# A change to a kernel

A Trainium2 kernel in Tile. Each change is traced through the code before it is run; then its result is given, and at the end why.

## The inputs

From the reference program:

~~~python
kernel_name = 'mk_macaron_d1_jaxref_r8_fc1be9'
def setup_inputs(seed: int=0):
    np.random.seed(seed)
    _w = jnp.asarray
    def _L0_attn_setup():
        import jax, jax.numpy as jnp
        import numpy as np
        import math
        D_MODEL = 128
        N_HEADS = 16
        D_HEAD = D_MODEL // N_HEADS
        BLOCK = 256
        ROPE_BASE = 10000.0
        B, N = (2, 256)
        HEAD_TYPES = np.arange(N_HEADS) % 4
        PI_BITS = (HEAD_TYPES >> 1 & 1).astype(np.float32)
        E_BITS = (HEAD_TYPES & 1).astype(np.float32)
        def _rotate(t, cos, sin):
            t1 = t[..., 0::2]
            t2 = t[..., 1::2]
            r1 = t1 * cos - t2 * sin
            r2 = t1 * sin + t2 * cos
            return jnp.stack([r1, r2], axis=-1).reshape(t.shape)
        key = jax.random.key(seed)
        k1, k2, k3 = jax.random.split(key, 3)
        x = jax.random.normal(k1, (B, N, D_MODEL), dtype=jnp.float32)
        w_qkv = jax.random.normal(k2, (D_MODEL, 3 * D_MODEL), dtype=jnp.float32) * D_MODEL ** (-0.5)
        w_o = jax.random.normal(k3, (D_MODEL, D_MODEL), dtype=jnp.float32) * D_MODEL ** (-0.5)
        log_xi = jnp.full((N_HEADS,), math.log(BLOCK / 8.0), dtype=jnp.float32)
        return {'x': x, 'w_qkv': w_qkv, 'w_o': w_o, 'log_xi': log_xi}
    _L0_attn_in = _L0_attn_setup()
    def _L0_ffn_setup():
        import jax, jax.numpy as jnp
        import numpy as np
        D_MODEL = 128
        D_FF = 512
        NUM_EXPERTS = 8
        TOP_K = 2
        BATCH = 4
        SEQ = 256
        key = jax.random.key(seed)
        ks = jax.random.split(key, 8)
        s = 0.02
        x = jax.random.normal(ks[0], (BATCH, SEQ, D_MODEL), dtype=jnp.float32)
        router_w = jax.random.normal(ks[1], (D_MODEL, NUM_EXPERTS), dtype=jnp.float32) * s
        router_b = jnp.zeros((NUM_EXPERTS,), dtype=jnp.float32)
        W1 = jax.random.normal(ks[2], (NUM_EXPERTS, D_MODEL, D_FF), dtype=jnp.float32) * s
        b1 = jnp.zeros((NUM_EXPERTS, D_FF), dtype=jnp.float32)
        W2 = jax.random.normal(ks[3], (NUM_EXPERTS, D_FF, D_MODEL), dtype=jnp.float32) * s
        b2 = jnp.zeros((NUM_EXPERTS, D_MODEL), dtype=jnp.float32)
        return {'x': x, 'router_w': router_w, 'router_b': router_b, 'W1': W1, 'b1': b1, 'W2': W2, 'b2': b2}
    _L0_ffn_in = _L0_ffn_setup()
    _d = {'L0_attn_x': _L0_attn_in['x'], 'L0_attn_w_qkv': _L0_attn_in['w_qkv'], 'L0_attn_w_o': _L0_attn_in['w_o'], 'L0_attn_log_xi': _L0_attn_in['log_xi'], 'L0_ffn_router_w': _L0_ffn_in['router_w'], 'L0_ffn_router_b': _L0_ffn_in['router_b'], 'L0_ffn_W1': _L0_ffn_in['W1'], 'L0_ffn_b1': _L0_ffn_in['b1'], 'L0_ffn_W2': _L0_ffn_in['W2'], 'L0_ffn_b2': _L0_ffn_in['b2']}
    _x0 = _d['L0_attn_x']
    _d['L0_attn_x'] = jax.random.normal(jax.random.fold_in(jax.random.key(seed), 1), (8, 512, 128), dtype=_x0.dtype)
    del _x0
    return _d
~~~

## The kernel

This version passes the check below. Parts that the changes do not touch are left out, as marked.

~~~python
from collections import deque
from contextlib import ExitStack, contextmanager
from functools import partial
import concourse.bass as bass
import concourse.tile as tile
from concourse import mybir
from concourse.bass import ts
from concourse.masks import make_causal_mask, make_identity, make_lower_triangular
from concourse._compat import with_exitstack
FP = mybir.dt.float32
BF = mybir.dt.bfloat16
I32 = mybir.dt.int32
AF = mybir.ActivationFunctionType
ALU = mybir.AluOpType
AX = mybir.AxisListType
PSUM = bass.MemoryType.PSUM
SP = mybir.EngineType.SP
P = 128
B, N, D = 8, 512, 128
T = N // P
H, DH = 16, 8
G = H // 4
SLOT = 32
E, FF = 8, 512
C = FF // P
LN_EPS = 1e-5
MASKED = -1e30
COL_POS = 8
COL_MAX = 9
SUM_LIMIT = 2.0**60
W_LIMIT = 1e15
LARGEST = 3.4e38
ROOMS = [(2, 384), (3, 512), (3, 512)]
CAP = max(cap for _, cap in ROOMS)
CT = CAP // P
STOP = object()
def common_constants(nc, const, aps, names):
    w = {}
    rw_sb = const.tile([P, E], FP, name=f"rw_{names}")
    nc.scalar.dma_start(rw_sb, aps["router_w"])
    rb_sb = const.tile([P, E], FP, name=f"rb_{names}")
    nc.scalar.dma_start(rb_sb, aps["router_b"].partition_broadcast(P))
    b1_sb = const.tile([E * C, P], FP, name=f"b1_{names}")
    nc.scalar.dma_start(b1_sb, aps["b1"].rearrange("e (c p) -> (e c) p", p=P))
    b2_sb = const.tile([E, D], FP, name=f"b2_{names}")
    nc.scalar.dma_start(b2_sb, aps["b2"])
    w1_sb = const.tile([P, E, FF], FP, name=f"w1_{names}")
    w2_sb = const.tile([P, E, C, D], FP, name=f"w2_{names}")
# ... lines 49 to 51 left out
    wqkv_sb = const.tile([P, 3 * D], FP, name=f"wqkv_{names}")
    nc.scalar.dma_start(wqkv_sb, aps["w_qkv"])
    wo_sb = const.tile([P, D], FP, name=f"wo_{names}")
    nc.scalar.dma_start(wo_sb, aps["w_o"])
    rope_sb = const.tile([P, 2, T, DH], FP, name=f"rope_{names}")
    nc.scalar.dma_start(rope_sb, aps["rope"])
    pos_sb = const.tile([P, T], FP, name=f"pos_{names}")
    nc.scalar.dma_start(pos_sb, aps["pos"])
    xi_sb = const.tile([P, H], FP, name=f"xi_{names}")
    nc.scalar.dma_start(xi_sb, aps["log_xi"].partition_broadcast(P))
    ident = const.tile([P, P], FP, name=f"ident_{names}")
    make_identity(nc, ident)
    sel = const.tile([E, E, P], FP, name=f"sel_{names}")
# ... lines 65 to 69 left out
    before = const.tile([P, E, E], FP, name=f"before_{names}")
# ... lines 71 to 75 left out
    neg_half = const.tile([P, T], FP, name=f"neg_half_{names}")
    nc.gpsimd.memset(neg_half, -0.5)
    nc.scalar.activation(xi_sb, xi_sb, AF.Exp)
    decay = const.tile([P, H], FP, name=f"decay_{names}")
# ... lines 80 to 87 left out
class General:
    def __init__(self, tc, ctx, aps, names, nb):
        self.tc, self.nc, self.names, self.nb = tc, tc.nc, names, nb
        nc = self.nc
        def pool(name, bufs, **kw):
            return ctx.enter_context(tc.tile_pool(name=f"{name}_{names}", bufs=bufs, **kw))
# ... lines 94 to 106 left out
        b1T = const.tile([P, E * C], FP, name=f"b1T_{names}")
        b1_ps = self.ps_t.tile([P, 512], FP, tag="tr", name=f"b1ps_{names}")
# ... lines 109 to 111 left out
        self.causal = const.tile([P, P], FP, name=f"causal_{names}")
        make_causal_mask(nc, self.causal, mask_val=MASKED)
        self.causal_T = const.tile([P, P], FP, name=f"causalT_{names}")
        make_lower_triangular(nc, self.causal_T, val=MASKED, diag=False)
        self.qpads, self.kpads, self.vpads = [], [], []
        for i in range(nb):
            q_ = const.tile([P, T, H, SLOT], FP, name=f"qpad_{i}_{names}")
            k_ = const.tile([P, T, H, SLOT], FP, name=f"kpad_{i}_{names}")
            v_ = const.tile([P, T, H, SLOT], FP, name=f"vpad_{i}_{names}")
# ... lines 121 to 132 left out
    def layernorm_T(self, xt, key):
        nc, small = self.nc, self.small
        stats = small.tile([P, T, 6], FP, tag="stats", name=f"stats_{key}")
        mv = small.tile([P, T, 2], FP, tag="mv", name=f"mv_{key}")
# ... lines 137 to 140 left out
        var = small.tile([P, T], FP, tag="var", name=f"var_{key}")
        nc.vector.tensor_scalar(var, mv[:, :, 1], LN_EPS, None, ALU.add)
        rstd = small.tile([P, T], FP, tag="rstd", name=f"rstd_{key}")
        nc.gpsimd.tensor_tensor(rstd, var, self.neg_half, ALU.pow)
        xn = self.p2.tile([P, T, D], FP, tag="xn", name=f"xn_{key}")
# ... lines 146 to 150 left out
        tp = self.ps_t.tile([P, N], FP, tag="tr", name=f"xnT_ps_{key}")
        for t in range(T):
            nc.tensor.transpose(tp[:, ts(t, P)], xn[:, t, :], self.ident)
        xnT = self.p2.tile([P, N], FP, tag="xnT", name=f"xnT_{key}")
        nc.vector.tensor_copy(xnT, tp)
        return xnT
    def router(self, xnT, key):
        nc, small = self.nc, self.small
        lp = self.ps_t.tile([P, 512], FP, tag="tr", name=f"lg_ps_{key}")
# ... lines 160 to 163 left out
        lg = small.tile([P, T, E], FP, tag="lg", name=f"lg_{key}")
# ... lines 165 to 170 left out
        gt = small.tile([P, T, E, E], FP, tag="gt", name=f"gt_{key}")
        eq = small.tile([P, T, E, E], FP, tag="eq", name=f"eq_{key}")
# ... lines 173 to 178 left out
        rank = small.tile([P, T, E], FP, tag="rank", name=f"rank_{key}")
        nc.vector.tensor_reduce(rank, gt, AX.X, ALU.add)
        top = small.tile([P, T], FP, tag="top", name=f"top_{key}")
        nc.vector.tensor_reduce(top, lg, AX.X, ALU.max)
        ex = small.tile([P, T, E], FP, tag="ex", name=f"ex_{key}")
# ... lines 184 to 188 left out
        tot = small.tile([P, T], FP, tag="tot", name=f"tot_{key}")
        nc.vector.tensor_reduce(tot, ex, AX.X, ALU.add)
        nc.vector.reciprocal(tot, tot)
        gates = small.tile([P, T, E], FP, tag="gates", name=f"gates_{key}")
# ... lines 193 to 195 left out
        gp = self.ps_t.tile([P, N], FP, tag="tr", name=f"gT_ps_{key}")
        for t in range(T):
            nc.tensor.transpose(gp[:E, ts(t, P)], gates[:, t, :], self.ident)
        gT = self.p2.tile([E, N], FP, tag="gT", name=f"gT_{key}")
        nc.vector.tensor_copy(gT, gp[:E, :])
        return gT
    def ffn(self, xt, dst, key):
# ... lines 203 to 205 left out
        bp = self.ps_t.tile([P, N], FP, tag="tr", name=f"b2_ps_{key}")
        nc.tensor.matmul(bp, self.b2_sb, gT, start=True, stop=True)
        acc = self.p2.tile([P, N], FP, tag="acc", name=f"acc_{key}")
        nc.scalar.copy(acc, bp)
        def up(e):
            h = self.p2.tile([P, C, N], FP, tag="h", name=f"h_{key}_{e}")
            for cc in range(C // 2):
                z = self.ps_big.tile([P, 2, N], FP, tag="big", name=f"z_{key}_{e}_{cc}")
# ... lines 214 to 228 left out
        def down(e, h):
            gbp = self.ps_t.tile([P, N], FP, tag="tr", name=f"gb_ps_{key}_{e}")
            nc.tensor.matmul(gbp, self.sel[:, e, :], gT, start=True, stop=True)
            gb = self.p3.tile([P, N], FP, tag="gb", name=f"gb_{key}_{e}")
            nc.scalar.copy(gb, gbp)
            y = self.ps_y.tile([P, N], FP, tag="y", name=f"y_{key}_{e}")
# ... lines 235 to 238 left out
            yg = self.p2.tile([P, N], FP, tag="yg", name=f"yg_{key}_{e}")
# ... lines 240 to 246 left out
        op = self.ps_t.tile([P, T, D], FP, tag="tr", name=f"accT_ps_{key}")
# ... lines 248 to 250 left out
    def qkv_slots(self, xt, key, i):
# ... lines 252 to 254 left out
        qkv = self.p2.tile([P, T, 3 * D], FP, tag="qkv", name=f"qkv_{key}")
        for t in range(T):
            pp = self.ps_t.tile([P, 512], FP, tag="tr", name=f"qkv_ps_{key}_{t}")
# ... lines 258 to 267 left out
        r = [self.p1.tile(shape, FP, tag=f"r{j}", name=f"r{j}_{key}") for j in range(4)]
# ... lines 269 to 280 left out
    def slots_T(self, pad, g, dst_name, tag, copy):
        tp = self.ps_t.tile([P, N], FP, tag="tr", name=f"{dst_name}_ps")
        for t in range(T):
            self.nc.tensor.transpose(
                tp[:, ts(t, P)],
                pad[:, t, 4 * g : 4 * g + 4, :].rearrange("p h s -> p (h s)"),
                self.ident,
            )
        dst = self.p2.tile([P, N], FP, tag=tag, name=dst_name)
        copy(dst, tp)
        return dst
    def scores_shifted(self, key, g, i, o):
# ... lines 293 to 296 left out
        for qt in range(T):
            n = (qt + 1) * P
            for pr in range(2):
                s = self.ps_big.tile([P, 2, N], FP, tag="big", name=f"s_{key}_{g}_{qt}_{pr}")
# ... lines 301 to 316 left out
        for kt in range(T):
            n = N - kt * P
            for pr in range(2):
                st = self.ps_big.tile(
# ... lines 321 to 332 left out
                ee = self.p3.tile([P, 2, N], FP, tag="ee", name=f"ee_{key}_{g}_{kt}_{pr}")
# ... lines 334 to 341 left out
    def attention(self, xt, dst, key, i):
        nc = self.nc
        self.qkv_slots(xt, key, i)
        o_tok = self.p2.tile([P, T, D], FP, tag="o_tok", name=f"o_tok_{key}")
        for g in range(G):
            o = self.ps_o.tile([P, N], FP, tag="o", name=f"o_{key}_{g}")
            self.scores_shifted(key, g, i, o)
            oT = self.p2.tile([P, N], FP, tag="oT", name=f"oT_{key}_{g}")
            nc.scalar.copy(oT, o)
            op = self.ps_t.tile([P, T, 4, SLOT], FP, tag="tr", name=f"otok_ps_{key}_{g}")
# ... lines 352 to 355 left out
            rec = self.small.tile([P, T, 4], FP, tag="rec", name=f"rec_{key}_{g}")
# ... lines 357 to 361 left out
        tp = self.ps_t.tile([P, N], FP, tag="tr", name=f"aT_ps_{key}")
        for t in range(T):
            nc.tensor.transpose(tp[:, ts(t, P)], o_tok[:, t, :], self.ident)
        aT = self.p2.tile([P, N], FP, tag="oT", name=f"aT_{key}")
        nc.scalar.copy(aT, tp)
        pp = self.ps_t.tile([P, T, D], FP, tag="tr", name=f"proj_ps_{key}")
# ... lines 368 to 372 left out
def general_path(tc, aps):
    with ExitStack() as ctx:
        s = General(tc, ctx, aps, "gen", 1)
        nc = tc.nc
        with tc.For_i(0, B, 1) as b:
            xt = s.xp.tile([P, T, D], FP, tag="x", name="x_gen")
            nc.sync.dma_start(xt, aps["x"][bass.ds(b, 1)].rearrange("o (t p) d -> p (o t) d", p=P))
            x1 = s.xo.tile([P, T, D], FP, tag="x1", name="x1_gen")
            s.ffn(xt, x1, "gf")
            x2 = s.xo.tile([P, T, D], FP, tag="x2", name="x2_gen")
            s.attention(x1, x2, "ga", 0)
            x3 = s.xo.tile([P, T, D], FP, tag="x3", name="x3_gen")
# ... lines 385 to 389 left out
    def __init__(self, seqs, cap, key, xs, ys):
        self.seqs, self.cap, self.key, self.xs, self.ys = seqs, cap, key, xs, ys
        self.ct = cap // P
        self.parts = [(t, min(3 if cap > 4 * P else 4, self.ct - t))
                      for t in range(0, self.ct, 3 if cap > 4 * P else 4)]
        self.placed = 0
        self.pieces = E * (len(self.parts) * (1 + C) + self.ct) + 1
class InTurn:
    def __init__(self, main):
        self.main = main
    def __getattr__(self, name):
        op = getattr(self.main.nc.gpsimd, name)
        def call(*args, **kw):
            ins = op(*args, **kw)
            self.main.in_turn(ins.ins)
            if name == "indirect_dma_start":
                self.main.behind_mark(ins.ins)
            return ins
        return call
class Main:
    def __init__(self, tc, ctx, aps):
        self.tc, self.nc, self.aps = tc, tc.nc, aps
        nc = self.nc
        def pool(name, bufs, **kw):
            return ctx.enter_context(tc.tile_pool(name=name, bufs=bufs, **kw))
# ... lines 415 to 423 left out
        self.jobs, self.mark = deque(), None
        self.adds, self.unit = deque(), 0
        const = self.const
        self.x = [const.tile([P, T, D], FP, name=f"x_{b}") for b in range(B)]
        def load(name, shape, src, engine=nc.sync):
            t = const.tile(shape, FP, name=name)
            engine.dma_start(t, src)
            return t
# ... lines 432 to 434 left out
        zeros = self.zeros = const.tile([P, CT, D], FP, name="zeros")
# ... lines 436 to 442 left out
        self.w1_sb = const.tile([P, E, FF], FP, name="w1_sb")
        self.w2_sb = const.tile([P, E, C, D], FP, name="w2_sb")
        self.b2_sb = const.tile([P, E, D], FP, name="b2_sb")
# ... lines 446 to 460 left out
        self.ident = ident = const.tile([P, P], FP, name="ident")
        make_identity(nc, ident)
        self.before = before = const.tile([P, E, E], FP, name="before")
# ... lines 464 to 468 left out
        self.neg_half = const.tile([P, T], FP, name="neg_half")
        nc.gpsimd.memset(self.neg_half, -0.5)
        self.earlier = const.tile([P, P], BF, name="earlier")
# ... lines 472 to 476 left out
        self.keep = const.tile([P, P], FP, name="keep")
# ... lines 478 to 482 left out
        self.ones = const.tile([P, P], BF, name="ones")
        nc.gpsimd.memset(self.ones, 1.0)
        self.ones_f = const.tile([P, 1], FP, name="ones_f")
        nc.gpsimd.memset(self.ones_f, 1.0)
        self.number = const.tile([P, E], FP, name="number")
# ... lines 488 to 491 left out
        self.counts = const.tile([1, 6, E], FP, name="counts")
        self.recs = const.tile([P, B, G, T, 4], FP, name="recs")
        self.ops, self.o_tok, self.normal, self.whole = {}, {}, {}, {}
    @contextmanager
    def banks(self, *pools):
        self.phase += 1
        with ExitStack() as ctx:
            for name, bufs in pools:
                setattr(self, f"ps_{name}", ctx.enter_context(
                    self.tc.tile_pool(name=f"ps_{name}_{self.phase}", bufs=bufs, space=PSUM)
                ))
            yield
    def in_turn(self, ins, scatter=False):
        last, scatters = self.turn
        for before in [last] if scatter else [last, *scatters]:
            if before is not None:
                self.tc.add_manual_dep(
                    ins, before.name,
                    mybir.DependencyInfo(
                        mybir.DependencyClass.NoSync, mybir.DependencyReason.DATA
                    ),
                    reason="order of the program",
                )
        self.turn = (last, [*scatters, ins]) if scatter else (ins, [])
    def behind_mark(self, ins):
        if self.mark is not None:
            self.tc.add_manual_dep(
                ins, self.mark.name,
                mybir.DependencyInfo(mybir.DependencyClass.Sync, mybir.DependencyReason.DATA),
                reason="transfers kept apart",
            )
    def transfer(self, second=False):
        if self.jobs and (
            not second or len(self.jobs) > 4 or any(urgent for urgent, _ in self.jobs)
        ):
            self.jobs.popleft()[1]()
    def additions(self):
        while self.adds and self.adds[0][0] <= self.unit:
            self.adds.popleft()[1]()
    def bank(self, shape, name):
        return self.ps_m.tile(shape, FP, tag="m", name=name)
    def bias_columns(self):
        nc = self.nc
        self.b1T = self.const.tile([P, E * C], FP, name="b1T")
        b1_ps = self.bank([P, 512], "b1_ps")
        nc.tensor.transpose(b1_ps[:, : E * C], self.b1_sb, self.ident[: E * C, : E * C])
        nc.vector.tensor_copy(self.b1T, b1_ps[:, : E * C])
    def load_x(self, *seqs):
        for b in seqs:
            self.nc.sync.dma_start(self.x[b], self.aps["x"][b].rearrange("(t p) d -> p t d", p=P))
    def clear(self, i):
        cap = ROOMS[i][1]
        self.nc.sync.dma_start(
            self.xs[i][: E * cap, :].rearrange("(p e r) d -> p e r d", p=P, e=E),
            self.zeros[:, : cap // P].unsqueeze(1).to_broadcast([P, E, cap // P, D]),
        )
    def slots(self):
        const = self.const
        self.qpad = const.tile([P, T, H, SLOT], FP, name="qpad")
        self.kpad = const.tile([P, T, H, SLOT], FP, name="kpad")
        self.vpads = [const.tile([P, T, H, SLOT], FP, name=f"vpad_{i}") for i in range(2)]
        for t_ in (self.qpad, self.kpad, *self.vpads):
            self.nc.scalar.copy(
                t_.rearrange("p t h s -> p (t h s)"),
                self.zeros[:, 0, 0:1].to_broadcast([P, T * H * SLOT]),
            )
    def attention_constants(self):
        nc, const = self.nc, self.const
        pos_sb, xi_sb = self.pos_sb, self.xi_sb
        nc.scalar.activation(xi_sb, xi_sb, AF.Exp)
        decay = const.tile([P, H], FP, name="decay")
        nc.vector.reciprocal(decay, xi_sb)
        nc.vector.memset(decay.rearrange("p (a two) -> p a two", two=2)[:, :, 0], 0.0)
        ndp = const.tile([P, T, H], FP, name="ndp")
        for t in range(T):
            nc.vector.tensor_scalar(
                ndp[:, t, :], decay, pos_sb[:, t : t + 1], -1.0, ALU.mult, ALU.mult
            )
        for t in range(T):
            self.pool.tensor_copy(self.qpad[:, t, :, COL_POS], decay)
        self.pool.tensor_copy(self.qpad[:, :, :, COL_MAX], ndp)
        nc.vector.tensor_copy(
            self.kpad[:, :, :, COL_POS], pos_sb.unsqueeze(2).to_broadcast([P, T, H])
        )
        self.pool.memset(self.kpad[:, :, :, COL_MAX], 1.0)
        for v_ in self.vpads:
            self.pool.memset(v_[:, :, :, DH], 1.0)
    def layernorm(self, xt, key):
        nc, small = self.nc, self.small
        stats = small.tile([P, T, 6], FP, tag="stats", name=f"stats_{key}")
        mv = small.tile([P, T, 2], FP, tag="mv", bufs=3, name=f"mv_{key}")
# ... lines 583 to 587 left out
        var = small.tile([P, T], FP, tag="var", name=f"var_{key}")
        nc.vector.tensor_scalar(var, mv[:, :, 1], LN_EPS, None, ALU.add)
        rstd = small.tile([P, T], FP, tag="rstd", bufs=3, name=f"rstd_{key}")
        self.pool.tensor_tensor(rstd, var, self.neg_half, ALU.pow)
        yield
        xn = self.p3.tile([P, T, D], FP, tag="xn", name=f"xn_{key}")
        for t in range(T):
# ... lines 595 to 597 left out
            )
        yield
        return xn
    def normalise(self, b):
        self.normal[b] = yield from self.layernorm(self.x[b], f"n{b}")
    def transposed(self, xn, key, copy):
        nc = self.nc
        tp = self.bank([P, N], f"xnT_ps_{key}")
        for t in range(T):
            nc.tensor.transpose(tp[:, ts(t, P)], xn[:, t, :], self.ident)
        xnT = self.p2.tile([P, N], FP, tag="xnT", name=f"xnT_{key}")
        copy(xnT, tp)
        return xnT
    def open_group(self, seqs, cap, i, key):
        const = self.const
        g = Group(seqs, cap, key, self.xs[i], self.ys[i])
        assert len(seqs) <= ROOMS[i][0] and cap <= ROOMS[i][1]
        g.to = const.tile([P, len(g.seqs), T, 2], I32, name=f"to_{key}")
        g.back = const.tile([P, len(g.seqs), T, 2], I32, name=f"back_{key}")
        g.gates = const.tile([P, len(g.seqs), T, 2], FP, name=f"gates_{key}")
        g.seen = const.tile([P, E], BF, name=f"seen_{key}")
        return g
    def route(self, g, i, urgent=False):
# ... lines 621 to 623 left out
        if b in self.normal:
            xn = self.normal.pop(b)
        else:
            xn = yield from self.layernorm(self.x[b], key)
        xnT = self.transposed(xn, key, nc.vector.tensor_copy)
        yield
        lp = self.bank([P, 512], f"lg_ps_{key}")
        for t in range(T):
# ... lines 632 to 634 left out
        lg = small.tile([P, T, E], FP, tag="lg", name=f"lg_{key}")
# ... lines 636 to 641 left out
        gt = small.tile([P, T, E, E], FP, tag="gt", name=f"gt_{key}")
        eq = small.tile([P, T, E, E], FP, tag="eq", name=f"eq_{key}")
# ... lines 644 to 649 left out
        rank = small.tile([P, T, E], FP, tag="rank", name=f"rank_{key}")
        yield
        nc.vector.tensor_reduce(rank, gt, AX.X, ALU.add)
        mask = small.tile([P, T, E], BF, tag="mask", name=f"mask_{key}")
# ... lines 654 to 664 left out
        if i > 0:
            nc.tensor.matmul(
                pos, self.ones, g.seen.unsqueeze(1).to_broadcast([P, T, E]),
                start=False, stop=True,
            )
        posb = small.tile([P, T, E], FP, tag="posb", name=f"posb_{key}")
# ... lines 671 to 674 left out
        sm = small.tile([P, T, 2, E], FP, tag="sm", name=f"sm_{key}")
# ... lines 676 to 680 left out
        nc.vector.tensor_scalar(g.back[:, i], g.to[:, i], E * g.cap - 1, None, ALU.min)
        def scatter(t, r):
            ins = nc.gpsimd.indirect_dma_start(
                out=g.xs[:, :],
                out_offset=bass.IndirectOffsetOnAxis(ap=g.to[:, i, t, r : r + 1], axis=0),
                in_=xn[:, t, :], in_offset=None,
            ).ins
            tc.declare_no_dep(ins, group=f"xs_{g.key}", reason="no row has two tokens")
            tc.add_to_no_dep_group(f"xs_{g.key}", ins)
            self.in_turn(ins, scatter=True)
            self.behind_mark(ins)
            g.placed += 1
        for t in range(T):
            for r in range(2):
                self.jobs.append((urgent, partial(scatter, t, r)))
        with nc.allow_low_precision(reason="counts of at most 32, exact in bf16"):
# ... lines 697 to 699 left out
            else:
                more = small.tile([P, E], BF, tag="more", name=f"more_{key}")
                nc.vector.tensor_reduce(more, by_e, AX.X, ALU.add)
                nc.vector.tensor_tensor(g.seen, g.seen, more, ALU.add)
        yield
        top = small.tile([P, T], FP, tag="top", name=f"top_{key}")
        nc.vector.tensor_reduce(top, lg, AX.X, ALU.max)
        ex = small.tile([P, T, E], FP, tag="ex", name=f"ex_{key}")
# ... lines 708 to 710 left out
        nc.scalar.activation(ex, ex, AF.Exp)
        yield
        nc.vector.scalar_tensor_tensor(ex, rank, 1.0, ex, ALU.is_equal, ALU.mult)
        e2 = small.tile([P, T], FP, tag="e2", name=f"e2_{key}")
        nc.vector.tensor_reduce(e2, ex, AX.X, ALU.max)
        tot = small.tile([P, T], FP, tag="tot", name=f"tot_{key}")
        nc.vector.tensor_scalar(tot, e2, 1.0, 2.0, ALU.add, ALU.mult)
        nc.vector.reciprocal(g.gates[:, i, :, 0], tot)
        nc.vector.tensor_tensor(g.gates[:, i, :, 1], g.gates[:, i, :, 0], e2, ALU.mult)
        yield
    def close_group(self, g, k):
        assert g.placed == 2 * T * len(g.seqs)
        nc = self.nc
        cp = self.bank([P, 512], f"cnt_ps_{g.key}")
        nc.tensor.matmul(cp[:1, :E], self.ones[:, 0:1], g.seen, start=True, stop=True)
        nc.vector.tensor_scalar(self.counts[:, k], cp[:1, :E], -float(g.cap), None, ALU.add)
    def experts(self, g):
        nc = self.nc
        key = g.key
        def fetch(e):
            xb = self.fp.tile([P, CT, D], FP, tag="xb", bufs=4, name=f"xb_{key}_{e}")
            nc.sync.dma_start(
                xb[:, : g.ct], g.xs[: E * g.cap, :].rearrange("(t p e) d -> e p t d", p=P, e=E)[e]
            )
            return xb
        def up(e, xb):
            xT = self.fp.tile([P, CAP], FP, tag="xT", name=f"xT_{key}_{e}")
            h = self.fp.tile([P, C, CAP], FP, tag="h", name=f"h_{key}_{e}")
            def turn(t0, nt):
                n0, n = t0 * P, nt * P
                tp = self.bank([P, N], f"xbT_ps_{key}_{e}_{t0}")
                for t in range(nt):
                    nc.tensor.transpose(tp[:, ts(t, P)], xb[:, t0 + t, :], self.ident)
                if self.evac == "act":
                    nc.scalar.copy(xT[:, n0 : n0 + n], tp[:, :n])
                else:
                    nc.vector.tensor_copy(xT[:, n0 : n0 + n], tp[:, :n])
# ... lines 748 to 765 left out
        def down(e, h):
            ys = self.fp.tile([P, CT, D], FP, tag="ysb", name=f"ysb_{key}_{e}")
# ... lines 768 to 812 left out
    def combine(self, g, i, dst=None, urgent=False, ahead=False):
        nc = self.nc
        b = g.seqs[i]
        x = self.x[b]
        self.whole[b] = False
        def add(t, yts):
            for r in range(2):
                nc.vector.scalar_tensor_tensor(
                    x[:, t, :], yts[r], g.gates[:, i, t, r : r + 1], x[:, t, :],
                    ALU.mult, ALU.add,
                )
            if t == T - 1:
                self.whole[b] = True
                if dst is not None:
                    nc.sync.dma_start(dst[b].rearrange("(t p) d -> p t d", p=P), x)
        yts = {}
        def gather(t, r):
            yt = self.yp.tile([P, D], FP, tag=f"yt{r}", name=f"yt_{g.key}_{b}_{t}_{r}")
            self.pool.indirect_dma_start(
                out=yt[:, :], out_offset=None, in_=g.ys[:, :],
                in_offset=bass.IndirectOffsetOnAxis(
                    ap=g.back[:, i, t, r : r + 1], axis=0
                ),
            )
            yts[t, r] = yt
            if r == 1:
                self.adds.append((self.unit + 2, partial(add, t, [yts[t, 0], yts[t, 1]])))
        new = [(urgent, partial(gather, t, r)) for t in range(T) for r in range(2)]
        if ahead:
            self.jobs.extendleft(reversed(new))
        else:
            self.jobs.extend(new)
        yield
    def project(self, b):
        nc = self.nc
        vpad = self.vpads[b % 2]
        key = f"a{b}"
        assert self.whole[b], b
        xn = yield from self.layernorm(self.x[b], key)
        xnT = self.transposed(xn, key, nc.vector.tensor_copy)
        yield
        qkv = self.p1.tile([P, T, 3 * D], FP, tag="qkv", name=f"qkv_{key}")
        for t in range(T):
            pp = self.bank([P, 512], f"qkv_ps_{key}_{t}")
            nc.tensor.matmul(
                pp[:, : 3 * D], xnT[:, ts(t, P)], self.wqkv_sb, start=True, stop=True
            )
            nc.scalar.copy(qkv[:, t, :], pp[:, : 3 * D])
            if t % 2:
                yield
        half = qkv[:, :, : 2 * D].rearrange("p t (a f) -> p t a f", f=32)
        t1 = half[:, :, :, 16:32:2]
        t2 = half[:, :, :, 17:32:2]
        shape = [P, T, 2 * G, DH]
        cos = self.rope_sb[:, 0].unsqueeze(2).to_broadcast(shape)
        sin = self.rope_sb[:, 1].unsqueeze(2).to_broadcast(shape)
        r = [self.p1.tile(shape, FP, tag=f"r{j}", name=f"r{j}_{key}") for j in range(4)]
        self.pool.tensor_tensor(r[0], t1, cos, ALU.mult)
        self.pool.tensor_tensor(r[1], t2, sin, ALU.mult)
        self.pool.tensor_tensor(r[2], t1, sin, ALU.mult)
        yield
        self.pool.tensor_tensor(r[3], t2, cos, ALU.mult)
        self.pool.tensor_tensor(t1, r[0], r[1], ALU.subtract)
        self.pool.tensor_tensor(t2, r[2], r[3], ALU.add)
        heads = qkv.rearrange("p t (s h d) -> p t s h d", s=3, d=DH)
        nc.vector.tensor_copy(vpad[:, :, :, :DH], heads[:, :, 2])
        yield
        nc.vector.tensor_scalar(
            self.qpad[:, :, :, :DH], heads[:, :, 0], float(DH) ** -0.5, None, ALU.mult
        )
        nc.vector.tensor_copy(self.kpad[:, :, :, :DH], heads[:, :, 1])
        yield
    def operands(self, b, g):
        for pad, name, copy in (
            (self.qpad, "qT", self.nc.vector.tensor_copy), (self.kpad, "kT", self.nc.scalar.copy)
        ):
            tp = self.bank([P, N], f"{name}_ps_{b}_{g}")
            for t in range(T):
                self.nc.tensor.transpose(
                    tp[:, ts(t, P)],
                    pad[:, t, 4 * g : 4 * g + 4, :].rearrange("p h s -> p (h s)"),
                    self.ident,
                )
            dst = self.p2.tile([P, N], FP, tag=name, name=f"{name}_{b}_{g}")
            copy(dst, tp)
            self.ops[b, g, name] = dst
            yield
    STEPS = [[(0, 0)], [(1, 0)], [(2, 0), (3, 256)]]
    def scores(self, b, g, s):
# ... lines 902 to 905 left out
        st = self.ps_st.tile([P, 4, N], FP, tag="st", name=f"st_{b}_{g}_{s}")
# ... lines 907 to 913 left out
        ee = self.p2.tile([P, 4, N], FP, tag="ee", name=f"ee_{b}_{g}_{s}")
# ... lines 915 to 918 left out
    def causal(self, s, ee, pr):
        parts = self.STEPS[s]
        d = ee.rearrange("p h (a c) -> p h a c", c=256)[:, 2 * pr : 2 * pr + 2, : len(parts), :P]
        ins = self.nc.vector.tensor_tensor(
            d, d,
            self.keep.unsqueeze(1).unsqueeze(1).to_broadcast([P, 2, len(parts), P]), ALU.min,
        )
        self.mark = ins.ins
    def values(self, b, g, s, ee):
        if s == 0:
            self.o = self.ps_o.tile([P, N], FP, tag="o", name=f"o_{b}_{g}")
# ... lines 930 to 939 left out
        oT = self.p2.tile([P, N], FP, tag="oT", name=f"oT_{b}_{g}")
        self.nc.scalar.copy(oT, self.o)
        return oT
    def outputs(self, b, g, oT):
        nc = self.nc
        if g == 0:
            self.o_tok[b] = self.p2.tile([P, T, D], FP, tag="o_tok", name=f"o_tok_{b}")
# ... lines 947 to 957 left out
    def finish(self, b):
        nc = self.nc
        tp = self.bank([P, N], f"aT_ps_{b}")
        for t in range(T):
            nc.tensor.transpose(tp[:, ts(t, P)], self.o_tok[b][:, t, :], self.ident)
        aT = self.p2.tile([P, N], FP, tag="oT", name=f"aT_{b}")
        nc.scalar.copy(aT, tp)
        yield
        pp = self.bank([P, T, D], f"proj_ps_{b}")
        for t in range(T):
            nc.tensor.matmul(
                pp[:, t, :], aT[:, ts(t, P)], self.wo_sb, start=True, stop=True
            )
        nc.vector.tensor_tensor(self.x[b], pp, self.x[b], ALU.add)
        yield
    def verdict(self, bad):
        nc = self.nc
        nr = B * G * T * 4
        flat = self.recs.rearrange("p b g t h -> p (b g t h)")
        spare = self.p1.tile([P, T * 3 * D], FP, tag="qkv", name="spare")
        okay, wok = spare[:, : nr + 3 * D], spare[:, nr + 3 * D : nr + 6 * D]
        nc.vector.tensor_scalar(okay[:, :nr], flat, 1.0 / SUM_LIMIT, None, ALU.is_ge)
        nc.vector.scalar_tensor_tensor(
            okay[:, :nr], flat, SUM_LIMIT, okay[:, :nr], ALU.is_le, ALU.mult
        )
        nc.vector.tensor_scalar(wok, self.wqkv_sb, -W_LIMIT, None, ALU.is_ge)
        nc.vector.scalar_tensor_tensor(
            okay[:, nr:], self.wqkv_sb, W_LIMIT, wok, ALU.is_le, ALU.mult
        )
        cnt = self.const.tile([P, 1], FP, name="okay_cnt")
        nc.vector.tensor_reduce(cnt, okay, AX.X, ALU.add)
        cp = self.bank([P, 512], "okay_ps")
        nc.tensor.matmul(cp[:1, :1], cnt, self.ones_f, start=True, stop=True)
        over = self.const.tile([1, 1], FP, name="over")
        nc.vector.tensor_reduce(
            over, self.counts.rearrange("o k e -> o (k e)"), AX.X, ALU.max
        )
        nc.vector.tensor_scalar(over, over, 0.5, None, ALU.is_gt)
        nc.vector.scalar_tensor_tensor(
            bad, cp[:1, :1], float(P * (nr + 3 * D)) - 0.5, over, ALU.is_lt, ALU.max
        )
@with_exitstack
# ... lines 1000 to 1015 left out
):
# ... lines 1017 to 1021 left out
    flags = ctx.enter_context(tc.tile_pool(name="flags", bufs=1))
    bad = flags.tile([1, 1], I32, name="bad")
    def run(*streams):
        for s in streams:
            for _ in s:
                pass
    def weave(*streams):
        steps = sorted(
            (a + (b - a) * (j + 0.5) / n, k)
            for k, (_, n, a, b) in enumerate(streams) for j in range(n)
        )
        for _, k in steps:
            next(streams[k][0], None)
        run(*(st[0] for st in streams))
    def take(stream, n):
        for _ in range(n):
            if next(stream, STOP) is STOP:
                return
            yield
    def chain(*streams):
        for s in streams:
            yield from s
    with ExitStack() as main:
# ... lines 1045 to 1048 left out
        }))
        f0 = m.open_group([0, 1], 384, 0, "f0")
        f1 = m.open_group([2, 3, 4], 512, 1, "f1")
        f2 = m.open_group([5, 6, 7], 512, 2, "f2")
        g0 = m.open_group([0, 1, 2], 512, 1, "g0")
        g1 = m.open_group([3, 4, 5], 512, 2, "g1")
        g2 = m.open_group([6, 7], 384, 0, "g2")
        order = [f0, f1, f2, g0, g1, g2]
        place = {True: {}, False: {}}
        for g in order:
            for i, b in enumerate(g.seqs):
                place[g.key[0] == "f"][b] = (g, i)
        def close(g):
            m.close_group(g, order.index(g))
        def opened(g):
            pieces = m.experts(g)
            next(pieces)
            return pieces
        def step(*streams):
            for st in streams:
                next(st, None)
        def transfers(n):
            for _ in range(n):
                m.transfer()
        units = [(b, g, s) for b in range(B) for g in range(G) for s in range(len(m.STEPS))]
        per = len(m.STEPS)
        seq = G * per
        first, core, tail, ends = -28, len(units), 111, 127
        due = {}
        def at(u, stream, steps, each=1):
            for k in range(0, steps, each):
                due.setdefault(u + k // each, []).append((stream, min(each, steps - k)))
        def routed(u, g, i, urgent=False):
            r = m.route(g, i, urgent)
            if g is not f1:
                at(u, r, 3)
                u += 3
            at(u, r, 6, 2)
        def combined(u, g, i, dst=None, urgent=False, ahead=False):
            at(u, m.combine(g, i, dst, urgent, ahead), 1)
        plan = [
            (f0, first, first, -15), (f1, -17, -15, 7), (f2, 5, 7, 41), (g0, 50, 52, 86),
            (g1, 85, 87, tail - 1), (g2, tail - 2, tail - 1, ends),
        ]
        fills = {}
        def surround(n, att):
            m.unit = n
            now = None
            for g, fetch, start, end in plan:
                if n == fetch:
                    close(g)
                    fills[g.key] = [opened(g), g.pieces]
                if n == end:
                    run(fills[g.key][0])
                if start <= n < end:
                    now, until = fills[g.key], end
            quota = min(now[1], -(-now[1] // (until - n))) if now else 0
            fill = now[0] if now else iter(())
            if now:
                now[1] -= quota
            if att:
                ee = m.scores(*units[n])
            last, m.oT = m.oT, None
            if m.held is not None:
                got = m.values(*m.held)
                if got is not None:
                    m.oT = (*m.held[:2], got)
            m.held = (*units[n], ee) if att else None
            m.evac = "dve" if att else "act"
            run(take(fill, 1 if quota else 0))
            m.evac = "act"
            if att:
                m.causal(units[n][2], ee, 0)
            m.transfer()
            if last is not None:
                m.outputs(*last)
            if att:
                m.causal(units[n][2], ee, 1)
            m.additions()
            work = due.pop(n, [])
            todo = max(quota - 1, 0)
            for k, (stream, steps) in enumerate(work):
                some = todo // (len(work) - k + 1)
                run(take(stream, steps))
                run(take(fill, some))
                todo -= some
            run(take(fill, todo))
            m.transfer(second=True)
        m.held = m.oT = None
        with m.banks(("m", 8)):
            n = [m.normalise(b) for b in range(5)]
            r = [m.route(f0, 0), m.route(f0, 1), m.route(f1, 0)]
            step(n[0], n[0], n[1], n[1], n[0], n[0])
            step(r[0], n[1], n[1], r[0], r[1], r[0], r[0])
            transfers(8)
            step(r[1], r[1], r[1], n[2], n[2], n[3], n[3], n[4], n[4])
            transfers(8)
            step(r[0], r[0], r[1], r[1], n[2], n[2], r[2], n[3], n[3], r[2], n[4], n[4], r[2], r[2])
            transfers(8)
            run(*r, *n)
            m.bias_columns()
            routed(first, f1, 1, urgent=True)
            routed(first + 2, f1, 2, urgent=True)
            routed(first + 1, f2, 0, urgent=True)
            combined(-15, f0, 0, urgent=True, ahead=True)
            routed(-15, f2, 1, urgent=True)
            combined(-11, f0, 1)
            routed(-8, f2, 2, urgent=True)
            at(-9, m.project(0), 9)
            at(-1, m.operands(0, 0), 2, 2)
            for b in range(B):
                u = b * seq
                if b == 2:
                    combined(8, f1, 0, urgent=True)
                elif b > 2:
                    combined(u - (19 if b == 5 else 20), *place[True][b], urgent=b == 5)
                if b > 0:
                    at(u - (9 if b == 1 else 10), m.project(b), 9)
                for g in range(G):
                    v = u + g * per
                    if g == 0 and b > 0:
                        at(v - 1, m.operands(b, g), 2, 2)
                    elif g > 0:
                        at(v - 2, m.operands(b, g), 2)
                at(u + seq + 2, m.finish(b), 2)
                routed(u + seq + 4, *place[False][b], urgent=b in (2, 5, 7))
            for i in range(3):
                combined(87, g0, i, out, urgent=True)
                combined(tail, g1, i, out, urgent=True)
            for u in range(first, 0):
                surround(u, False)
                if u == first:
                    m.attention_constants()
                    m.load_x(5, 6, 7)
                    m.clear(2)
        with m.banks(("st", 1), ("o", 1), ("m", 3)):
            for u in range(core + 2):
                surround(u, u < core)
        with m.banks(("m", 8)):
            for u in range(core + 2, ends):
                surround(u, False)
                if u == tail:
                    m.verdict(bad)
            run(fills["g2"][0])
            assert not due, due
            for i in range(2):
                run(m.combine(g2, i, out))
            m.mark = None
            while m.jobs:
                m.transfer()
                m.unit += 1
                m.additions()
            m.unit += 2
            m.additions()
    flag = nc.values_load(
        bad[0:1, 0:1], min_val=0, max_val=1,
        skip_runtime_bounds_check_because="a comparison gives 0 or 1",
    )
    with tc.If(flag > 0):
        general_path(tc, aps)
_INS = [
# ... lines 1210 to 1212 left out
def _shape_constants():
    import numpy as np
    p = np.arange(N, dtype=np.float32)
    inv_freq = np.float32(10000.0) ** (-(np.arange(0, DH, 2, dtype=np.float32) / DH))
    theta = (p[:, None] * inv_freq[None, :].astype(np.float32)).astype(np.float64)
    table = np.stack([np.cos(theta), np.sin(theta)])
    table = np.concatenate([table, table], axis=-1).reshape(2, T, P, DH)
    rope = np.ascontiguousarray(table.transpose(2, 0, 1, 3)).astype(np.float32)
    return rope, np.ascontiguousarray(p.reshape(T, P).T)
def kernel(**inputs):
# ... lines 1223 to 1232 left out
    for name, a in given:
        arrays[f"in_{name}_dram"] = a
        args.append(
            nc.dram_tensor(
# ... lines 1237 to 1239 left out
    args.append(nc.dram_tensor("out_0_dram", (B, N, D), FP, kind="ExternalOutput").ap())
# ... lines 1241 to 1245 left out
~~~

## The check

Each version is built for the chip and then run in the instruction-level simulator with its race detector on. The run must end, and the outputs must be finite and agree with the reference within bounds. A version can fail by a data race, a semaphore race, a deadlock, NaN or inf, wrong values, a read of memory that it has not written, or a refusal by the build. The simulator fills memory that was never written with NaN and refuses most reads of bytes that still belong to an earlier tile. Tile gives a tile its slot at its first write; tiles of one tag take their slots in the order in which the code first writes them, while other ready work may be reordered; a deadlock over slots is found when the kernel is built. The race detector takes semaphore waits and drains, with what follows from them, as order. Queue order serves between TensorE's matmuls and transposes, except in the row-tile case below; on another engine it does not order a compute instruction's write after an earlier compute instruction's read, whatever the distance. It also counts as data races, when nothing orders them, two engines on one PSUM bank and 32-partition quadrant, reads included; two matmuls from different row tiles of one tiling mode into one bank and quadrant; and two Pool instructions in which different Q7 cores both read or both write the same 16 partitions, the cores being counted from each operand's start partition. A wait on an engine's compute instruction covers its earlier compute instructions. Most reads of SBUF or PSUM bytes last written under another tensor's name are refused, padding included.

## Change 1, to the kernel above

~~~diff
--- before.py
+++ after.py
@@ -520,6 +520,12 @@
                 mybir.DependencyInfo(mybir.DependencyClass.Sync, mybir.DependencyReason.DATA),
                 reason="transfers kept apart",
             )
+    def enter(self, transfers, urgent, ahead):
+        new = [(urgent, transfer) for transfer in transfers]
+        if ahead:
+            self.jobs.extendleft(reversed(new))
+        else:
+            self.jobs.extend(new)
     def transfer(self, second=False):
         if self.jobs and (
             not second or len(self.jobs) > 4 or any(urgent for urgent, _ in self.jobs)
@@ -617,7 +623,7 @@
         g.gates = const.tile([P, len(g.seqs), T, 2], FP, name=f"gates_{key}")
         g.seen = const.tile([P, E], BF, name=f"seen_{key}")
         return g
-    def route(self, g, i, urgent=False):
+    def route(self, g, i, urgent=False, ahead=False):
         nc, small, tc = self.nc, self.small, self.tc
         b = g.seqs[i]
         key = f"{g.key}_{b}"
@@ -690,9 +696,7 @@
             self.in_turn(ins, scatter=True)
             self.behind_mark(ins)
             g.placed += 1
-        for t in range(T):
-            for r in range(2):
-                self.jobs.append((urgent, partial(scatter, t, r)))
+        self.enter([partial(scatter, t, r) for t in range(T) for r in range(2)], urgent, ahead)
         with nc.allow_low_precision(reason="counts of at most 32, exact in bf16"):
             by_e = mask.rearrange("p t e -> p e t")
             if i == 0:
@@ -837,11 +841,7 @@
             yts[t, r] = yt
             if r == 1:
                 self.adds.append((self.unit + 2, partial(add, t, [yts[t, 0], yts[t, 1]])))
-        new = [(urgent, partial(gather, t, r)) for t in range(T) for r in range(2)]
-        if ahead:
-            self.jobs.extendleft(reversed(new))
-        else:
-            self.jobs.extend(new)
+        self.enter([partial(gather, t, r) for t in range(T) for r in range(2)], urgent, ahead)
         yield
     def project(self, b):
         nc = self.nc
@@ -986,6 +986,7 @@
         )
         cnt = self.const.tile([P, 1], FP, name="okay_cnt")
         nc.vector.tensor_reduce(cnt, okay, AX.X, ALU.add)
+        yield
         cp = self.bank([P, 512], "okay_ps")
         nc.tensor.matmul(cp[:1, :1], cnt, self.ones_f, start=True, stop=True)
         over = self.const.tile([1, 1], FP, name="over")
@@ -996,6 +997,7 @@
         nc.vector.scalar_tensor_tensor(
             bad, cp[:1, :1], float(P * (nr + 3 * D)) - 0.5, over, ALU.is_lt, ALU.max
         )
+        yield
 @with_exitstack
 def macaron_kernel(
     ctx: ExitStack,
@@ -1073,22 +1075,22 @@
         units = [(b, g, s) for b in range(B) for g in range(G) for s in range(len(m.STEPS))]
         per = len(m.STEPS)
         seq = G * per
-        first, core, tail, ends = -28, len(units), 111, 127
+        first, core, tail, ends = -29, len(units), 113, 129
         due = {}
         def at(u, stream, steps, each=1):
             for k in range(0, steps, each):
                 due.setdefault(u + k // each, []).append((stream, min(each, steps - k)))
-        def routed(u, g, i, urgent=False):
-            r = m.route(g, i, urgent)
+        def routed(u, g, i, urgent=False, ahead=False):
+            r = m.route(g, i, urgent, ahead)
             if g is not f1:
                 at(u, r, 3)
                 u += 3
-            at(u, r, 6, 2)
+            at(u, r, 6)
         def combined(u, g, i, dst=None, urgent=False, ahead=False):
             at(u, m.combine(g, i, dst, urgent, ahead), 1)
         plan = [
-            (f0, first, first, -15), (f1, -17, -15, 7), (f2, 5, 7, 41), (g0, 50, 52, 86),
-            (g1, 85, 87, tail - 1), (g2, tail - 2, tail - 1, ends),
+            (f0, first, first, -16), (f1, -18, -16, 6), (f2, 4, 6, 43), (g0, 52, 54, 89),
+            (g1, 87, 89, tail - 1), (g2, tail - 2, tail - 1, ends),
         ]
         fills = {}
         def surround(n, att):
@@ -1137,7 +1139,7 @@
         m.held = m.oT = None
         with m.banks(("m", 8)):
             n = [m.normalise(b) for b in range(5)]
-            r = [m.route(f0, 0), m.route(f0, 1), m.route(f1, 0)]
+            r = [m.route(f0, 0), m.route(f0, 1), m.route(f1, 0), m.route(f1, 1, True)]
             step(n[0], n[0], n[1], n[1], n[0], n[0])
             step(r[0], n[1], n[1], r[0], r[1], r[0], r[0])
             transfers(8)
@@ -1145,36 +1147,35 @@
             transfers(8)
             step(r[0], r[0], r[1], r[1], n[2], n[2], r[2], n[3], n[3], r[2], n[4], n[4], r[2], r[2])
             transfers(8)
-            run(*r, *n)
+            step(r[2], r[2], r[3], r[3], r[3], r[3])
+            run(*r[:3], *n)
             m.bias_columns()
-            routed(first, f1, 1, urgent=True)
-            routed(first + 2, f1, 2, urgent=True)
-            routed(first + 1, f2, 0, urgent=True)
-            combined(-15, f0, 0, urgent=True, ahead=True)
-            routed(-15, f2, 1, urgent=True)
-            combined(-11, f0, 1)
-            routed(-8, f2, 2, urgent=True)
-            at(-9, m.project(0), 9)
+            at(first, r[3], 2)
+            routed(first, f1, 2, urgent=True)
+            routed(first, f2, 0, urgent=True)
+            combined(-16, f0, 0, urgent=True, ahead=True)
+            routed(-17, f2, 1, urgent=True)
+            combined(-13, f0, 1)
+            routed(-10, f2, 2, urgent=True)
+            at(-10, m.project(0), 9)
             at(-1, m.operands(0, 0), 2, 2)
             for b in range(B):
                 u = b * seq
                 if b == 2:
-                    combined(8, f1, 0, urgent=True)
+                    combined(6, f1, 0, urgent=True, ahead=True)
                 elif b > 2:
-                    combined(u - (19 if b == 5 else 20), *place[True][b], urgent=b == 5)
+                    combined(u - (17 if b == 5 else 21), *place[True][b], urgent=b == 5, ahead=b == 5)
                 if b > 0:
-                    at(u - (9 if b == 1 else 10), m.project(b), 9)
+                    at(u - 11, m.project(b), 9)
                 for g in range(G):
-                    v = u + g * per
-                    if g == 0 and b > 0:
-                        at(v - 1, m.operands(b, g), 2, 2)
-                    elif g > 0:
-                        at(v - 2, m.operands(b, g), 2)
+                    if b + g > 0:
+                        at(u + g * per - 2, m.operands(b, g), 2)
                 at(u + seq + 2, m.finish(b), 2)
-                routed(u + seq + 4, *place[False][b], urgent=b in (2, 5, 7))
+                routed(u + seq + 4, *place[False][b], urgent=b in (2, 5, 6, 7), ahead=b == 7)
             for i in range(3):
-                combined(87, g0, i, out, urgent=True)
+                combined(89, g0, i, out, urgent=True)
                 combined(tail, g1, i, out, urgent=True)
+            at(tail, m.verdict(bad), 2)
             for u in range(first, 0):
                 surround(u, False)
                 if u == first:
@@ -1187,8 +1188,6 @@
         with m.banks(("m", 8)):
             for u in range(core + 2, ends):
                 surround(u, False)
-                if u == tail:
-                    m.verdict(bad)
             run(fills["g2"][0])
             assert not due, due
             for i in range(2):
~~~

### Trace

**Step 1. The diff in order.**
- `enter` is new on Main. It wraps jobs as `(urgent, transfer)` pairs and puts them at the left or right of `self.jobs`.
- `route` takes `ahead` and queues its eight scatters through `enter`. The rows of `g.xs` are unchanged.
- `combine` queues its eight gathers through `enter`. Tags `yt0` and `yt1` are unchanged.
- `verdict` gains two yields. It uses tag `qkv`, one bank of tag `m`, `over` and `bad`.
- `first, tail, ends` become -29, 113, 129, and `plan` moves.
- `routed` passes `ahead`, and its last six steps go one per unit instead of two.
- The preamble adds `r[3] = m.route(f1, 1, True)`, steps it four times and runs only `r[:3]`.
- The due times of routes, combines, projects and operands move. `verdict` becomes due work at `tail`.

**Step 2. `enter` and the queue.** The old gather list was `[... for t in range(T) for r in range(2)]`, followed by the same extend or extendleft. The old scatter loop appended `(urgent, partial(scatter, t, r))` in t, r order. `extendleft(reversed(new))` leaves t=0, r=0 at the front. With `ahead=False` both callers queue exactly what they did before, so this closes.

**Step 3. `r[3]` in the preamble.** How many steps does a route have? The routes of normalised sequences are scheduled as 6 steps, and the others as 3 more for the layernorm. In the preamble `transfers(8)` follows the fourth step of `r[0]`, so the scatters and the update of `g.seen` fall in step 4. Part of `route` is left out, but this count agrees with the three `transfers(8)` calls of the preamble.

`r[3]` needs `b in self.normal` with b=3. `n[3]` gets two nexts in the second block and two in the third. Three layernorm yields mean that the fourth next sets `self.normal[3]`. The new line `step(r[2], r[2], r[3], r[3], r[3], r[3])` comes later, so `xn` is taken from there.

`g.seen` of f1 is written by `r[2]` in its step 4, before `r[3]` reads it. The eight scatters of `r[3]` stay queued, and `at(first, r[3], 2)` runs steps 5 and 6. This order is sound.

**Step 4. Do f1's assertions hold?** `close(f1)` now comes at n=-18 and needs `g.placed == 24`. Sequence 2 placed 8 in the preamble. Sequence 3 has 8 urgent jobs queued, and each unit takes two: -29, -28 and -27 place 6, and -26 places the rest. Sequence 4 has its steps at -29 to -24, so its scatters enter at -26. They are issued by about -22. The count holds.

**Step 5. f2's first route.** The new line is `routed(first, f2, 0, urgent=True)` with first=-29. f2 is not f1, so `at(u, r, 3)` puts one step each into `due[-29]`, `due[-28]` and `due[-27]`. The remaining six go to -26 to -21.

The old line was `routed(first + 1, f2, 0, ...)` with first=-28, so its first step ran at -27, the second trip of the loop.

f2 is `m.open_group([5, 6, 7], 512, 2, "f2")`, so index 0 is b=5. The preamble normalises `range(5)`, that is 0 to 4, so 5 is not in `self.normal`. The branch is `xn = yield from self.layernorm(self.x[b], key)`, reading `self.x[5]`.

Question: who writes `x[5]`, and when? The loop is:

`for u in range(first, 0): surround(u, False)`, then `if u == first:` with `m.attention_constants()` and `m.load_x(5, 6, 7)`.

By hand, first trip: `surround(-29, False)` runs to its end. Inside it, `work = due.pop(n, [])` holds `r[3]`, the f1 route of index 2 and this f2 route, and `run(take(stream, steps))` advances each. The f2 route therefore enters `layernorm(self.x[5])`. Only after `surround` returns does `load_x(5, 6, 7)` issue `self.nc.sync.dma_start(self.x[b], ...)`.

**Step 6. Does the first layernorm step really read x?** Lines 583 to 587 are left out. What is printed: `stats` and `mv` come first; the hidden lines fill `mv`, since `var` is formed from `mv[:, :, 1]` next; two yields are printed and three steps are budgeted, so one yield lies in the hidden lines. A yield placed ahead of every read of `xt` would escape, with the first step reading nothing. The steps budgeted suggest instead statistics, then a yield, then the aggregate. The place of that yield is not shown, so a small doubt remains.

**Step 7. Might x[5] be loaded elsewhere?** `self.x` is made with `const.tile([P, T, D], ...)`, which writes nothing. `__init__` and lines 1045 to 1048 are partly left out. The explicit `load_x(5, 6, 7)`, with five normalised sequences before it, shows which sequences are loaded late. A second load of 5 elsewhere would make it redundant, and nothing printed later changes `x[5]` before the combine. So the first writer shown is that load.

Could Tile move the load in front? Dependencies come from the traced access order. A read traced before a write is a write-after-read, which holds the load back behind the read. Nothing makes the read wait for a later DMA. The statistics would thus be taken from bytes no one wrote, which hold NaN.

**Step 8. The other sequences of f2.** b=6 is `routed(-17, f2, 1)` and b=7 is `routed(-10, f2, 2)`, both long after the load. Those two close.

**Step 9. Combines against projects.** Sequence 0: gathers enter at -16, after `run(fills[g.key][0])` at n == end has finished f0. One goes at -16, two each at -15 to -13, and the last at -12, so its addition is due at -10. `m.additions()` precedes the due work at -10, where `project(0)` asserts `self.whole[b]`. Sequence 5 has the same spacing: 43 to 47, addition at 49, project at 60-11=49. Sequence 2: enters at 6, last at 10, added at 12, project at 13. All hold.

**Step 10. Later closes.** g0 at 52: b=2 is routed at 40, scatters enter at 46, and the last goes about 50. g1 at 87: b=5 is routed at 76, enters at 82, and is done by 86. g2 at 111: b=7 is routed at 100 and enters at 106 at the front, with nine chances through 110 for eight jobs. The counts are enough.

**Step 11. `verdict`.** It runs at 113 and 114, inside the last `banks(("m", 8))` block, and `bad` is written before `nc.values_load`. The last `recs` come from the core units, before 98. One extra yield between the reduce and the matmul changes only the issue order.

**Step 12. Weighing.** One fault stands: at unit -29 the layernorm of sequence 5 is traced before `load_x(5, 6, 7)`. It depends on Python order, so it occurs on every schedule, unless the hidden yield precedes the first read. NaN downstream or a builder complaint are lesser forms; the unwritten read itself comes first. The forecast is a refusal for reading memory that was never written.

Verdict before the run: it reads memory that it has not written, or goes out of bounds (chance of passing: 6 in 100).

### Result

The version read memory that it had not written, or went out of bounds.

~~~text
RuntimeError: Attempt to read data for sbuf tensor x_5_85 (id: 12) accessed memory that's uninitialized
~~~

## Trying a fix

Step 5 already finds the fault. The message's `x_5` is `self.x[5]`, which f2's first route reads in `surround(-29, False)`, while `m.load_x(5, 6, 7)` is traced only after that call returns. The load has to stand in front of the loop, which keeps the changed schedule.

~~~diff
--- before.py
+++ after.py
@@ -1177,9 +1177,9 @@
                 combined(tail, g1, i, out, urgent=True)
             at(tail, m.verdict(bad), 2)
+            m.load_x(5, 6, 7)
             for u in range(first, 0):
                 surround(u, False)
                 if u == first:
                     m.attention_constants()
-                    m.load_x(5, 6, 7)
                     m.clear(2)
         with m.banks(("st", 1), ("o", 1), ("m", 3)):
~~~

With the load traced first, the layernorm of sequence 5 at -29 waits for it. `clear(2)` stays after the first unit, and f2's first scatters enter only at -23, so it still precedes them. No tile is added. Counted by hand, the closes at -18, 4, 52, 87 and 111 find their scatters placed. What remains is a hidden second fault, mainly slots of `small` or `p3`, whose sizes are not printed, where routes now overlap. Chance of passing: 86 in 100.

The patched version passed the check.

The run confirms that tracing the load before the loop is enough, and no second fault showed; the patched version was not run on a chip. The patch cures the fault: the first layernorm step of sequence 5 now depends on the DMA. It keeps the change's schedule and gives up only the load's place behind the first unit. Nothing in the passing run bears out the feared shortage of slots in `small` or `p3`.

## Why change 1 failed

The rule comes from the code and the message: Tile derives dependencies from the traced accesses, so a read traced before the DMA never waits for it.

Before the change, `routed(first + 1, f2, 0, urgent=True)` with `first` at -28 put that first step at -27. That was the second trip of the loop, and the first trip, at -28, had already traced the load at its end.

On a chip (not run) the statistics would come from whatever bytes SBUF held, so the routing of sequence 5 would be wrong: real harm.

The trace in hindsight. The forecast was right, by the right cause. Step 5 decided it.

Step 10's "the last goes about 50" for g0 is loose, and the exact unit is 51. By Step 9's count the last gather of sequence 5 goes at 47, ahead of these scatters. One scatter then goes at 47 and two each at 48, 49 and 50, so the eighth goes at 51. `close(g0)` at 52 still holds.

Steps 6 and 7 rested on left-out lines: the place of the hidden yield, and any other load of `x[5]`. The result settles both: the first step reads `x[5]`, and nothing writes it earlier. The patched version bears this out, since moving that one load is all it does.

To carry over. When a schedule change moves a step earlier, check in Python order that every load whose bytes the step reads is traced before it.
